# A change to a kernel

A Trainium2 kernel in Tile for eight cores. Each change is traced through the code before it is run; then its result is given, and at the end why.

## The reference

~~~python
import numpy as np
import jax
import jax.numpy as jnp
def _softmax(x, axis=-1):
    return jax.nn.softmax(x, axis=axis)
def _gelu(x):
    return jax.nn.gelu(x, approximate=True)
def _silu(x):
    return jax.nn.silu(x)
def _sigmoid(x):
    return jax.nn.sigmoid(x)
def _layernorm(x, axis=-1, eps=1e-05):
    m = jnp.mean(x, axis=axis, keepdims=True)
    v = jnp.var(x, axis=axis, keepdims=True)
    return (x - m) / jnp.sqrt(v + eps)
def _scatter_add(tgt, idx, src, axis=0):
    return tgt.at[idx].add(src)
def _segment_sum(src, seg, n):
    return jax.ops.segment_sum(src, seg, n)
kernel_name = 'mk_adaln_d1_jaxref_r8_361d2b'
def setup_float32(seed: int=0):
    np.random.seed(seed)
    _w = jnp.asarray
    def _L0_attn_setup():
        import jax, jax.numpy as jnp
        import numpy as np
        import math
        B, T, E = (2, 256, 256)
        G, QPG, D = (4, 4, 128)
        def sinusoidal_pe(t, d, dtype):
            pos = jnp.arange(t, dtype=jnp.float32)[:, None]
            i = jnp.arange(0, d, 2, dtype=jnp.float32)
            inv_freq = jnp.exp(-(jnp.log(10000.0) * i / d))
            ang = pos * inv_freq
            pe = jnp.zeros((t, d), dtype=jnp.float32)
            pe = pe.at[:, 0::2].set(jnp.sin(ang)).at[:, 1::2].set(jnp.cos(ang))
            return pe.astype(dtype)
        key = jax.random.key(0)
        ks = jax.random.split(key, 6)
        s = lambda fan_in: 1.0 / math.sqrt(fan_in)
        return {'x': jax.random.normal(ks[0], (B, T, E), dtype=jnp.float32), 'wq': jax.random.uniform(ks[1], (E, G * QPG * D), jnp.float32, -s(E), s(E)), 'bq': jax.random.uniform(ks[2], (G * QPG * D,), jnp.float32, -s(E), s(E)), 'wkv': jax.random.uniform(ks[3], (E, 2 * G * D), jnp.float32, -s(E), s(E)), 'bkv': jax.random.uniform(ks[4], (2 * G * D,), jnp.float32, -s(E), s(E)), 'wo': jax.random.uniform(ks[5], (G * QPG * D, E), jnp.float32, -s(G * QPG * D), s(G * QPG * D))}
    _L0_attn_in = _L0_attn_setup()
    def _L0_ffn_setup():
        import jax, jax.numpy as jnp
        import numpy as np
        NUM_EXPERTS_PER_TOK = 2
        key = jax.random.key(0)
        k1, k2, k3, k4 = jax.random.split(key, 4)
        B, S, D, O, E = (4, 256, 256, 256, 8)
        x = jax.random.normal(k1, (B, S, D), dtype=jnp.float32)
        gate_w = jax.random.normal(k2, (E, D), dtype=jnp.float32) * (1.0 / np.sqrt(D))
        expert_w = jax.random.normal(k3, (E, O, D), dtype=jnp.float32) * (1.0 / np.sqrt(D))
        expert_b = jax.random.normal(k4, (E, O), dtype=jnp.float32) * 0.01
        return {'x': x, 'gate_w': gate_w, 'expert_w': expert_w, 'expert_b': expert_b}
    _L0_ffn_in = _L0_ffn_setup()
    _L0_c = _w((lambda *s: np.random.randn(*s).astype(np.float32) * 0.05)(2, 256))
    _L0_wmod = _w((lambda *s: np.random.randn(*s).astype(np.float32) * 0.05)(256, 6 * 256) * 256 ** (-0.5))
    _d = {'L0_attn_x': _L0_attn_in['x'], 'L0_attn_wq': _L0_attn_in['wq'], 'L0_attn_bq': _L0_attn_in['bq'], 'L0_attn_wkv': _L0_attn_in['wkv'], 'L0_attn_bkv': _L0_attn_in['bkv'], 'L0_attn_wo': _L0_attn_in['wo'], 'L0_ffn_gate_w': _L0_ffn_in['gate_w'], 'L0_ffn_expert_w': _L0_ffn_in['expert_w'], 'L0_ffn_expert_b': _L0_ffn_in['expert_b'], 'L0_c': _L0_c, 'L0_wmod': _L0_wmod}
    _x0 = _d['L0_attn_x']
    _d['L0_attn_x'] = jax.random.normal(jax.random.fold_in(jax.random.key(0), 1), (2, 1024, 256), dtype=_x0.dtype)
    del _x0
    return _d
def reference_float32(L0_attn_x, L0_attn_wq, L0_attn_bq, L0_attn_wkv, L0_attn_bkv, L0_attn_wo, L0_ffn_gate_w, L0_ffn_expert_w, L0_ffn_expert_b, L0_c, L0_wmod):
    def _L0_attn_ref(x, wq, bq, wkv, bkv, wo):
        import jax, jax.numpy as jnp
        import numpy as np
        import math
        B, T, E = (2, 256, 256)
        G, QPG, D = (4, 4, 128)
        def sinusoidal_pe(t, d, dtype):
            pos = jnp.arange(t, dtype=jnp.float32)[:, None]
            i = jnp.arange(0, d, 2, dtype=jnp.float32)
            inv_freq = jnp.exp(-(jnp.log(10000.0) * i / d))
            ang = pos * inv_freq
            pe = jnp.zeros((t, d), dtype=jnp.float32)
            pe = pe.at[:, 0::2].set(jnp.sin(ang)).at[:, 1::2].set(jnp.cos(ang))
            return pe.astype(dtype)
        b, t, e = x.shape
        q = (x @ wq + bq).reshape(b, t, G, QPG, D).transpose(0, 2, 3, 1, 4)
        kv = (x @ wkv + bkv).reshape(b, t, G, 1, 2 * D).transpose(0, 2, 3, 1, 4)
        k, v = (kv[..., :D], kv[..., D:])
        pe = sinusoidal_pe(t, D, x.dtype)
        q = q + pe
        k = k + pe
        scores = jnp.einsum('bgqtd,bgksd->bgqts', q, k) / math.sqrt(D)
        causal = jnp.tril(jnp.ones((t, t), dtype=bool))
        scores = jnp.where(causal, scores, -jnp.inf)
        probs = jax.nn.softmax(scores, axis=-1)
        out = jnp.einsum('bgqts,bgksd->btgqd', probs, v).reshape(b, t, G * QPG * D)
        return out @ wo
    def _L0_ffn_ref(x, gate_w, expert_w, expert_b):
        import jax, jax.numpy as jnp
        import numpy as np
        NUM_EXPERTS_PER_TOK = 2
        B, S, D = x.shape
        xf = x.reshape(B * S, D)
        gate_logits = xf @ gate_w.T
        top_vals, top_idx = jax.lax.top_k(gate_logits, NUM_EXPERTS_PER_TOK)
        w = jax.nn.softmax(top_vals.astype(jnp.float32), axis=-1).astype(x.dtype)
        y_all = jnp.einsum('td,eod->teo', xf, expert_w) + expert_b[None, :, :]
        y_sel = jnp.take_along_axis(y_all, top_idx[:, :, None], axis=1)
        out = jnp.sum(y_sel * w[:, :, None], axis=1)
        return out.reshape(B, S, -1)
    x = L0_attn_x
    mod = (_silu(L0_c) @ L0_wmod).reshape(L0_c.shape[0], 6, 1, -1)
    sa, ca, ga, sb, cb, gb = (mod[:, 0], mod[:, 1], mod[:, 2], mod[:, 3], mod[:, 4], mod[:, 5])
    ga = (2 * (ga >= 0) - 1) * jnp.maximum(jnp.abs(ga), 0.25)
    gb = (2 * (gb >= 0) - 1) * jnp.maximum(jnp.abs(gb), 0.25)
    h = _layernorm(x, axis=-1) * (1 + ca) + sa
    x = x + ga * _L0_attn_ref(h, L0_attn_wq, L0_attn_bq, L0_attn_wkv, L0_attn_bkv, L0_attn_wo)
    h = _layernorm(x, axis=-1) * (1 + cb) + sb
    x = x + gb * _L0_ffn_ref(h, L0_ffn_gate_w, L0_ffn_expert_w, L0_ffn_expert_b)
    return x
_drawn_inputs = setup_float32
def setup_float32(seed=0):
    import zlib
    import numpy as np
    out = dict(_drawn_inputs(seed))
    spreads = {}
    factors = {'L0_attn_wq': 6.173,
     'L0_attn_bq': 8.0,
     'L0_attn_wkv': 3.393,
     'L0_attn_bkv': 5.693,
     'L0_attn_wo': 3.031,
     'L0_ffn_expert_b': 38.134}
    for name, (base, spread) in spreads.items():
        noise = np.random.default_rng([zlib.crc32(name.encode()), seed]).standard_normal(out[name].shape)
        drawn = base * np.exp(spread * noise) if base else spread * noise
        out[name] = jnp.asarray(drawn.astype(out[name].dtype))
    for name, factor in factors.items():
        out[name] = (out[name] * factor).astype(out[name].dtype)
    return out
def setup_inputs():
    return {k: jnp.asarray(v).astype(jnp.bfloat16) for k, v in setup_float32(0).items()}
def reference(**inputs):
    out = reference_float32(**{k: v.astype(jnp.float32) for k, v in inputs.items()})
    return jax.tree.map(lambda v: v.astype(jnp.bfloat16), out)
~~~

## The kernel

This version passes the check below. Parts that the changes do not touch are left out, as marked.

~~~python
import ml_dtypes
import numpy as np
import concourse.bass as bass
from concourse import mybir
BF = mybir.dt.bfloat16
F32 = mybir.dt.float32
ALU = mybir.AluOpType
ACT = mybir.ActivationFunctionType
T = 1024
E = 256
D = 128
NH = 4
SCALE = float(1.0 / np.sqrt(128.0))
EPS = 1e-5
RL_MIN = 1e-30
RL_MAX = 1e30
def input_shard_spec():
    grp = ("core_b", "hbm")
    return {
        "L0_attn_x": ("core_a", None, None),
        "L0_attn_wq": (None, grp),
        "L0_attn_bq": (grp,),
        "L0_attn_wkv": (None, grp),
        "L0_attn_bkv": (grp,),
        "L0_attn_wo": (grp, None),
        "L0_ffn_expert_w": (("core_a", "core_b", "hbm"), None, None),
    }
def _bf(a):
    return np.ascontiguousarray(a, dtype=np.float32).astype(ml_dtypes.bfloat16)
def _pe_t():
    pos = np.arange(T, dtype=np.float32)[:, None]
    i = np.arange(0, D, 2, dtype=np.float32)
    inv_freq = np.exp(-(np.log(np.float32(10000.0)) * i / np.float32(D))).astype(np.float32)
    ang = pos * inv_freq
    pe = np.zeros((T, D), dtype=np.float32)
    pe[:, 0::2] = np.sin(ang)
    pe[:, 1::2] = np.cos(ang)
    return _bf(pe.T)
def _sel():
    s = np.zeros((5, 128, 128), dtype=np.float32)
    for q in range(128):
        s[4, q, (q % 8) * 16 + q // 8] = 1.0
    for t in range(4):
        for k in range(128):
            b, i = k // 64, k % 16
            s[t, k, b * 64 + t * 16 + i] = 1.0
    return _bf(s.transpose(1, 0, 2))
def kernel(tc, ins, outs):
# ... lines 49 to 65 left out
    ):
        V, S, P, G = nc.vector, nc.scalar, nc.tensor, nc.gpsimd
        x_sb = cp.tile([128, 8, E], BF, name="x_sb")
        x_res = cp.tile([128, 8, E], BF, name="x_res")
        c3 = cp.tile([3, E], BF, name="c3")
        wmod_sb = cp.tile([128, 2, 6 * E], BF, name="wmod_sb")
        wkv_sb = cp.tile([128, 2, 256], BF, name="wkv_sb")
        wq_sb = cp.tile([128, 2, 512], BF, name="wq_sb")
        peT = cp.tile([128, T], BF, name="peT")
        b6 = cp.tile([6, D], BF, name="b6")
        ew_sb = cp.tile([128, 2, E], BF, name="ew_sb")
        wo_sb = cp.tile([128, NH, E], BF, name="wo_sb")
        gw_sb = cp.tile([8, E], BF, name="gw_sb")
        eb_sb = cp.tile([16, E], BF, name="eb_sb")
        sel = cp.tile([128, 5, 128], BF, name="sel")
        ident = cp.tile([128, 128], BF, name="ident")
        ones_bf = cp.tile([128, 128], BF, name="ones_bf")
        eps_t = cp.tile([128, 1], F32, name="eps_t")
        warm = cp.tile([128, 512], BF, name="warm")
        s6 = cp.tile([128, 2, 8], BF, name="s6")
        sg = cp.tile([128, 2, 4], F32, name="sg")
        modT = cp.tile([128, 16, 4], F32, name="modT")
        ca1 = cp.tile([128, 2], F32, name="ca1")
        gT = cp.tile([128, 2, 2, 4], F32, name="gT")
        gc1 = cp.tile([128, 2, 2, 4], F32, name="gc1")
        gc2 = cp.tile([128, 2, 2, 4], F32, name="gc2")
        hT = [cp.tile([128, T], BF, name=f"hT{k}") for k in range(2)]
        mv = cp.tile([128, 8, 2], F32, name="mv")
        rstd = cp.tile([128, 8], F32, name="rstd")
        xn = cp.tile([128, 8, E], BF, name="xn")
        bT = cp.tile([128, 8], F32, name="bT")
        KT = cp.tile([128, T], BF, name="KT")
        QT = cp.tile([128, NH, T], BF, name="QT")
        rla = cp.tile([128, 8, NH], F32, name="rla")
        Va = cp.tile([128, 8, 130], BF, name="Va")
        wo_ga = cp.tile([128, NH, E], BF, name="wo_ga")
        gaR = cp.tile([128, E], BF, name="gaR")
        gwT = cp.tile([128, 2, 8], BF, name="gwT")
        bmask = cp.tile([128, 2], F32, name="bmask")
        sb2 = cp.tile([128, 2, 2], BF, name="sb2")
        sbe = cp.tile([2, E], BF, name="sbe")
        sbG = cp.tile([2, 8, E], BF, name="sbG")
        sbr = cp.tile([16, E], BF, name="sbr")
        sgR = cp.tile([128, 8], F32, name="sgR")
        selm = cp.tile([128, 4, 128], BF, name="selm")
        qident = cp.tile([128, 128], BF, name="qident")
        sbW = cp.tile([16, E], BF, name="sbW")
        gbR = cp.tile([128, E], F32, name="gbR")
        cbR = cp.tile([128, E], F32, name="cbR")
        sbR = cp.tile([128, E], F32, name="sbR")
        WeT = cp.tile([128, 8, 2, E], BF, name="WeT")
        ewT = cp.tile([128, 2, E], BF, name="ewT")
        PIECES = ((0, 4, E), (4, 3, E + 2), (7, 1, E + 4))
        pay = [cp.tile([128, n * w], BF, name=f"pay{q}") for q, n, w in PIECES]
        rcv = [cp.tile([128, n * w], BF, name=f"rcv{q}") for q, n, w in PIECES]
        fin = [cp.tile([128, 8, E], BF, name=f"fin{p}") for p in range(2)]
        mine = [cp.tile([128, E], BF, name=f"mine{p}") for p in range(2)]
        rcv_s = [cp.tile([128, 4 * E], BF, name=f"rcv_s{p}") for p in range(2)]
        fin_s = [cp.tile([128, 8, E], BF, name=f"fin_s{p}") for p in range(2)]
        mine_s = [cp.tile([128, E], BF, name=f"mine_s{p}") for p in range(2)]
# ... lines 126 to 131 left out
        ) as cc, tc.manual_schedule():
            def all_gather(dst, src, sem):
                inc = cc.remote_dma_broadcast_einops(dst, src, remote_sem=sem, repeat="R p f -> S p R f")
                cc.wait_inc(sem, inc, acquire=[dst])
            def all_to_all(dst, src, sem):
                inc = cc.remote_dma_broadcast_einops(dst, src, remote_sem=sem, rearrange="R (S i) f -> S (R i) f")
                cc.wait_inc(sem, inc, acquire=[dst])
# ... lines 139 to 173 left out
            def warm_up(n, pool=psM, tag="m"):
                pw = pool.tile([128, 512], F32, tag=tag, name="ps_warm")
                for _ in range(n):
                    P.matmul(pw[:], lhsT=warm[:, 0:128], rhs=warm[:], start=True, stop=True)
            def mod_matmuls(lo, hi, pool=psM, tag="m"):
                psm = pool.tile([128, 512], F32, tag=tag, name="ps_mod")
# ... lines 180 to 189 left out
                hi_t = cp.tile([128, 8, 4], F32, name=f"modhi{lo}")
                V.tensor_copy(hi_t[:, 0 : hi - lo, 0:3], v[:, :, 0:3])
                return v, hi_t
            def mod_finish(lo, hi, v, hi_t):
                V.tensor_tensor(modT[:, lo:hi, 0:3], hi_t[:, 0 : hi - lo, 0:3], v[:, :, 3:6], ALU.add)
            reps = {}
            def rep_of(name, src, own=False):
                reps[name] = []
                for k in range(2):
                    t = cp.tile([128, 128], BF, name=f"rep_{name}{k}")
                    if own:
                        G.tensor_copy(t[:], src[:, k, 0:1].broadcast_to([128, 128]))
                    else:
                        G.tensor_copy(
                            t[:].rearrange("p (b m) -> p b m", b=2),
                            src[:, k, 1:3].unsqueeze(2).broadcast_to([128, 2, 64]),
                        )
                    reps[name].append(t)
            def row_of(name):
                psr = psM.tile([128, 512], F32, tag="m", name="ps_row")
                for k in range(2):
                    P.matmul(
                        psr[:, k * 128 : (k + 1) * 128], lhsT=reps[name][k][:], rhs=ident[:], start=True, stop=True
                    )
                return psr[:, 0:E]
            def stats(ns):
                sts = []
                for n in ns:
                    st = wp.tile([128, 6], F32, tag="st", bufs=4, name="st")
                    V.bn_stats(st[:], x_sb[:, n, :])
                    sts.append(st)
                for n, st in zip(ns, sts):
                    V.bn_aggr(mv[:, n, :], st[:])
            def rstd_of(dst, var):
                t1 = wp.tile([128, 8], F32, tag="lnv", name="lnv")
                n = dst.shape[1]
                S.activation(t1[:, 0:n], var, ACT.Ln, bias=eps_t[:])
                S.activation(dst, t1[:, 0:n], ACT.Exp, scale=-0.5)
            def normalise(n, eng=V):
                eng.tensor_scalar(
                    xn[:, n, :], x_sb[:, n, :], mv[:, n, 0:1], rstd[:, n : n + 1], ALU.subtract, ALU.mult
                )
            pst = {}
            def ln_transposes(n, w, pool=psM, tags=("m", "m")):
                if n % w == 0:
                    for k in range(2):
                        pst[k] = pool.tile([128, w * 128], BF, tag=tags[k], name=f"ps_t{k}")
                c = (n % w) * 128
                for k in range(2):
                    P.transpose(pst[k][:, c : c + 128], xn[:, n, k * 128 : (k + 1) * 128], ident[:])
            def hT_evac(cs, both=False):
                V.tensor_scalar(hT[0][:, cs], pst[0][:], ca1[:, 0:1], modT[:, 0, 0:1], ALU.mult, ALU.add)
                if both:
                    V.tensor_scalar(hT[1][:, cs], pst[1][:], ca1[:, 1:2], modT[:, 1, 0:1], ALU.mult, ALU.add)
                else:
                    S.activation(hT[1][:, cs], pst[1][:], ACT.Identity, bias=modT[:, 1, 0:1], scale=ca1[:, 1:2])
            def proj(cs, w, dst, bias, eng, pool, tag):
                n = cs.stop - cs.start
                ps = pool.tile([128, 512], F32, tag=tag, name="ps_qk")
# ... lines 249 to 257 left out
                else:
                    t = wp.tile([128, 512], BF, tag="qb", bufs=3, name="qb")
                    S.activation(t[:], ps[:], ACT.Identity, bias=bias)
                    V.tensor_tensor(dst, t[:], peT[:, cs], ALU.add)
            def k_proj(cs, eng, pool=psM, tag="m"):
                proj(cs, wkv_sb[:, :, 0:128], KT[:, cs], bT[:, 4:5], eng, pool, tag)
            def q_proj(cs, h, eng, pool=psS, tag="S"):
                proj(cs, wq_sb[:, :, h * 128 : (h + 1) * 128], QT[:, h, cs], bT[:, h : h + 1], eng, pool, tag)
            def v_proj(n0, n1, eng, pool=psM, tag="m"):
                psv = pool.tile([128, n1 - n0, 128], F32, tag=tag, name="ps_v")
                for n in range(n0, n1):
                    for k in range(2):
                        P.matmul(
                            psv[:, n - n0, :], lhsT=hT[k][:, n * 128 : (n + 1) * 128], rhs=wkv_sb[:, k, 128:256],
                            start=(k == 0), stop=(k == 1),
                        )
                if eng == "dve":
                    V.tensor_copy(Va[:, n0:n1, 0:128], psv[:])
                else:
                    S.copy(Va[:, n0:n1, 0:128], psv[:])
            pts = {}
            acc_o = {}
            LAST_BANK = ((0, 0), (0, 1), (1, 0), (0, 2))
            def s_unit(qt, kb):
                pss = psS.tile([128, 512], F32, tag="S", name="ps_s")
# ... lines 283 to 286 left out
                pt = pp.tile([128, 512], BF, tag="P", name="pt")
# ... lines 288 to 295 left out
            def pv_unit(qt, kb, first, last):
                if first:
                    acc_o[0] = psO.tile([128, 512], F32, tag="oA", name="ps_oA")
                    acc_o[1] = psO.tile([128, 512], F32, tag="oB", name="ps_oB")
                pt = pts.pop((qt, kb))
                for h in range(NH):
                    i, c = LAST_BANK[h] if qt == 7 else (h // 2, h % 2)
                    P.matmul(
                        acc_o[i][:, c * 129 : c * 129 + 129],
# ... lines 305 to 311 left out
            def o_evac(qt):
                at, rls, ovs = [], [], []
                for i in range(2):
                    ov = acc_o[i][:, 0:258].rearrange("p (h c) -> p h c", h=2)
                    rl = rla[:, qt, 2 * i : 2 * i + 2]
                    V.reciprocal(rl, ov[:, :, 128])
                    rls.append(rl)
                    ovs.append(ov)
                for i in range(2):
                    t = wp.tile([128, 2, 128], BF, tag=f"at{i}", name="at")
                    if i == 1:
                        for h in range(2):
                            S.mul(t[:, h, :], ovs[i][:, h, 0:128], rls[i][:, h : h + 1])
                    else:
                        V.tensor_tensor(
                            t[:], ovs[i][:, :, 0:128], rls[i].unsqueeze(2).broadcast_to([128, 2, 128]), ALU.mult
                        )
                    at.append(t)
                at_of[qt] = at
            def o_transposes(qt):
                at = at_of.pop(qt)
                aT = [wp.tile([128, 2, 128], BF, tag=f"aT{i}", bufs=4, name="aT") for i in range(2)]
                psa = psM.tile([128, NH, 128], BF, tag="m", name="ps_at")
                for h in range(NH):
                    P.transpose(psa[:, h, :], at[h // 2][:, h % 2, :], sel[:, 4, :])
                for i in range(2):
                    V.tensor_scalar(aT[i][:], psa[:, 2 * i : 2 * i + 2, :], bT[:, 5:6], None, ALU.add)
                aT_of[qt] = aT
            def last_evac():
                ovs = [acc_o[0][:, 0:387].rearrange("p (h c) -> p h c", h=3), acc_o[1][:, 0:129]]
                rl = rla[:, 7, :]
                V.reciprocal(rl[:, 0:3], ovs[0][:, :, 128])
                V.reciprocal(rl[:, 3:4], ovs[1][:, 128:129])
                at01 = cp.tile([128, 2, 128], BF, name="at01")
                at2 = cp.tile([128, 128], BF, name="at2")
                at3 = cp.tile([128, 128], BF, name="at3")
# ... lines 348 to 350 left out
                S.mul(at2[:], ovs[1][:, 0:128], rl[:, 3:4])
                V.tensor_scalar(at3[:], ovs[0][:, 2, 0:128], rl[:, 2:3], None, ALU.mult)
                return at01, at2, at3
            def last_transposes(at01, at2, at3):
                aT01 = cp.tile([128, 2, 128], BF, name="aT01")
                aT2 = cp.tile([128, 128], BF, name="aT2")
                aT3 = cp.tile([128, 128], BF, name="aT3")
                pa = psM.tile([128, 2, 128], BF, tag="m", name="ps_a01")
                pb = psS.tile([128, 128], BF, tag="S", name="ps_a2")
                pc = psM.tile([128, 128], BF, tag="m", name="ps_a3")
# ... lines 361 to 363 left out
                P.transpose(pc[:], at3[:], sel[:, 4, :])
                V.tensor_scalar(aT01[:], pa[:], bT[:, 5:6], None, ALU.add)
                S.activation(aT2[:], pb[:], ACT.Identity, bias=bT[:, 5:6])
                V.tensor_scalar(aT3[:], pc[:], bT[:, 5:6], None, ALU.add)
                return aT01[:, 0, :], aT01[:, 1, :], aT2[:], aT3[:]
            def last_proj(aT):
                hf = E // 2
                ps = [psO.tile([128, 512], F32, tag="oAoB"[2 * i : 2 * i + 2], name="ps_lp") for i in range(2)]
# ... lines 372 to 378 left out
                V.scalar_tensor_tensor(
                    pay[2][:, 0:hf], x_res[:, 7, 0:hf], 0.25, ps[0][:, 0:hf], ALU.mult, ALU.add,
                    accum_out=pay[2][:, E : E + 1],
                )
                with nc.allow_low_precision(reason="the row sums travel as bf16, like the rows"):
                    S.activation(
                        pay[2][:, hf:E], ps[1][:, 0:hf], ACT.Identity, accum_out=pay[2][:, E + 1 : E + 2]
                    )
            def out_proj(qt):
                aT = aT_of.pop(qt)
                piece = 0 if qt < 4 else 1
                q0, _, w = PIECES[piece]
                c = (qt - q0) * w
                psp = psM.tile([128, 512], F32, tag="m", name="ps_p")
# ... lines 393 to 397 left out
                V.scalar_tensor_tensor(
                    pay[piece][:, c : c + E], x_res[:, qt, :], 0.25, psp[:, 0:E], ALU.mult, ALU.add,
                    accum_out=pay[piece][:, c + E : c + E + 1] if piece else None,
                )
            WOVEN, SLOW = range(2)
            def moe(p, mode, src, mine, fin, sems):
                ps1 = psM.tile([128, 512], F32, tag="m", name="ps_x1")
# ... lines 405 to 407 left out
                st = wp.tile([128, 6], F32, tag="st", bufs=4, name="st2")
                V.bn_stats(st[:], ps1[:, 0:E])
                mv2 = wp.tile([128, 2], F32, tag="mv2", name="mv2")
                V.bn_aggr(mv2[:], st[:])
                yield
                rs2 = wp.tile([128, 1], F32, tag="rs2", name="rs2")
                rstd_of(rs2[:], mv2[:, 1:2])
                xc = wp.tile([128, E], F32, tag="xc", name="xc")
                V.scalar_tensor_tensor(xc[:], ps1[:, 0:E], mv2[:, 0:1], cbR[:], ALU.subtract, ALU.mult)
                yield
                x1 = wp.tile([128, E], BF, tag="x1", name="x1")
                S.copy(x1[:], ps1[:, 0:E])
                h2 = wp.tile([128, E], BF, tag="h2", name="h2")
                V.scalar_tensor_tensor(h2[:], xc[:], rs2[:], sbR[:], ALU.mult, ALU.add)
                yield
                h2T = []
                if mode == WOVEN:
                    pst2 = psM.tile([128, 2, 128], BF, tag="m", name="ps_h2")
                    for k in range(2):
                        P.transpose(pst2[:, k, :], h2[:, k * 128 : (k + 1) * 128], ident[:])
                    t = wp.tile([128, 2, 128], BF, tag="h2Tw", name="h2Tw")
                    V.tensor_copy(t[:], pst2[:])
                    h2T = [t[:, 0, :], t[:, 1, :]]
                else:
                    for k in range(2):
                        pst2 = psM.tile([128, 128], BF, tag="m", name="ps_h2")
                        P.transpose(pst2[:], h2[:, k * 128 : (k + 1) * 128], ident[:])
                        t = wp.tile([128, 128], BF, tag=f"h2T{k}", name=f"h2T{k}")
                        if k == 0:
                            V.tensor_copy(t[:], pst2[:])
                        else:
                            S.copy(t[:], pst2[:])
                        h2T.append(t[:])
                yield
                psg = psM.tile([128, 512], F32, tag="m", name="ps_g")
                for k in range(2):
                    P.matmul(psg[:, 0:8], lhsT=h2T[k], rhs=gwT[:, k, :], start=(k == 0), stop=(k == 1))
                def y_mm(j):
                    if mode == WOVEN and j % 2 == 0:
                        psy = psO.tile([128, 512], F32, tag="acc", name="ps_y")
                    elif mode == WOVEN:
                        psy = psM.tile([128, 512], F32, tag="m", name="ps_y")
                    else:
                        psy = psS.tile([128, 512], F32, tag="S", name="ps_y")
                    for k in range(2):
                        P.matmul(
                            psy[:], lhsT=h2T[k], rhs=WeT[:, 2 * j : 2 * j + 2, k, :],
                            start=(k == 0), stop=(k == 1),
                        )
                    return psy
                psy = {}
                psy[0] = y_mm(0)
                yield
                lg_t = wp.tile([128, 8], F32, tag="lg", name="lg")
                V.tensor_copy(lg_t[:], psg[:, 0:8])
                lg = lg_t[:]
                mx = wp.tile([128, 8], F32, tag="mx", name="mx")
                V.max(mx[:], lg)
                nm = wp.tile([128, 1], F32, tag="nm", name="nm")
                V.tensor_scalar(nm[:], mx[:, 0:1], -1.0, None, ALU.mult)
                ee = wp.tile([128, 8], F32, tag="ee", name="ee")
                S.activation(ee[:], lg, ACT.Exp, bias=nm[:])
                yield
                ww = wp.tile([128, 8], F32, tag="ww", name="ww")
                sm = wp.tile([128, 1], F32, tag="sm", name="sm")
                V.scalar_tensor_tensor(ww[:], lg, mx[:, 1:2], ee[:], ALU.is_ge, ALU.mult, accum_out=sm[:])
                wb = wp.tile([128, 8], BF, tag="wb", name="wb")
                (V if mode == WOVEN else G).tensor_copy(wb[:], ww[:])
                psw = psM.tile([128, 128], BF, tag="m", name="ps_w")
                wT = wp.tile([8, 128], BF, tag="wT", name="wT")
                t1 = wp.tile([128, E], BF, tag="t1", name="t1")
                acc = wp.tile([128, E], F32, tag="acc", name="acc")
                def y_add(j):
                    for i in range(2):
                        e = 2 * j + i
                        y = psy[j][:, i * E : (i + 1) * E]
                        if e == 0:
                            V.tensor_scalar(acc[:], y, ww[:, 0:1], None, ALU.mult)
                        else:
                            V.scalar_tensor_tensor(acc[:], y, ww[:, e : e + 1], acc[:], ALU.mult, ALU.add)
                y_add(0)
                yield
                P.transpose(psw[0:8, :], wb[:], ident[:])
                V.tensor_copy(wT[:], psw[0:8, :])
                psy[1] = y_mm(1)
                y_add(1)
                yield
                psy[2] = y_mm(2)
                y_add(2)
                yield
                if mode == WOVEN:
                    psy[3] = psS.tile([128, 512], F32, tag="S", name="ps_y")
                    for k in range(2):
                        P.matmul(
                            psy[3][:], lhsT=h2T[k], rhs=WeT[:, 6:8, k, :], start=(k == 0), stop=(k == 1)
                        )
                    V.reciprocal(sm[:], sm[:])
                    yield
                    y7 = cp.tile([128, E], BF, name="y7")
                    S.mul(y7[:], psy[3][:, E : 2 * E], ww[:, 7:8])
                    yield
                    V.scalar_tensor_tensor(acc[:], psy[3][:, 0:E], ww[:, 6:7], acc[:], ALU.mult, ALU.add)
                    yield
                    psb = psS.tile([128, 512], F32, tag="S", name="ps_acc")
                else:
                    psy[3] = y_mm(3)
                    y_add(3)
                    V.reciprocal(sm[:], sm[:])
                    psb = psM.tile([128, 512], F32, tag="m", name="ps_acc")
                P.matmul(psb[:, 0:E], lhsT=wT[:], rhs=eb_sb[0:8, :], start=True, stop=(mode != WOVEN))
                if mode == WOVEN:
                    P.matmul(psb[:, 0:E], lhsT=ident[:], rhs=y7[:], start=False, stop=True)
                V.scalar_tensor_tensor(acc[:], psb[:, 0:E], 1.0, acc[:], ALU.mult, ALU.add)
                V.scalar_tensor_tensor(t1[:], acc[:], sm[:], gbR[:], ALU.mult, ALU.mult)
                yield
                V.tensor_tensor(mine[p][:], t1[:], x1[:], ALU.add)
                all_gather(fin[p][:], mine[p][:], sems[0])
            def fill(n):
                if n:
                    pw = psO.tile([128, 512], F32, tag="acc", name="ps_fill")
                for _ in range(n):
                    P.matmul(pw[:, 0:E], lhsT=ident[:], rhs=warm[:, 0:E], start=True, stop=True)
            def moe_last(src):
                ps1 = [psM.tile([128, 512], F32, tag="m", name=f"ps_x{i}") for i in range(2)]
                def x1_mm(t):
                    for c in (E, E + 1):
                        P.matmul(
                            ps1[0][:, E : E + 1], lhsT=selm[:, t, :], rhs=src[t][:, c : c + 1],
                            start=(t == 0 and c == E), stop=(t == 3 and c > E), skip_group_check=True,
                        )
                    for i in range(2):
                        P.matmul(
                            ps1[i][:, 0:E], lhsT=sel[:, t, :], rhs=src[t][:, 0:E], start=(t == 0 and i == 1),
                            stop=(t == 3), skip_group_check=True,
                        )
# ... lines 543 to 546 left out
                mean = cp.tile([128, 1], F32, name="mean")
                V.tensor_copy(mean[:], ps1[0][:, E : E + 1])
                xc = wp.tile([128, E], BF, tag="h2", name="xcb")
                V.scalar_tensor_tensor(xc[:], ps1[0][:, 0:E], ps1[0][:, E : E + 1], cbR[:], ALU.subtract, ALU.mult)
                junk = cp.tile([128, E], BF, name="junk")
                ssq = cp.tile([128, 1], F32, name="ssq")
                S.activation(junk[:], ps1[1][:, 0:E], ACT.Square, bias=mean[:], scale=-1.0, accum_out=ssq[:])
                lnv = cp.tile([128, 1], F32, name="lnv2")
                rs = cp.tile([128, 1], F32, name="rs")
                std = cp.tile([128, 1], F32, name="std")
# ... lines 557 to 559 left out
                bstd = cp.tile([128, 2], BF, name="bstd")
                yield
                G.tensor_scalar(bstd[:], bmask[:], std[:], None, ALU.mult)
                fill(FILL[3])
                pst2 = psS.tile([128, 2, 128], BF, tag="S", name="ps_h2")
                for k in range(2):
                    P.transpose(pst2[:, k, :], xc[:, k * 128 : (k + 1) * 128], ident[:])
                xT = cp.tile([128, 2, 128], BF, name="xT")
                V.tensor_copy(xT[:], pst2[:])
                fill(FILL[4])
                psg = psS.tile([128, 512], F32, tag="S", name="ps_g")
                for k in range(2):
                    P.matmul(psg[:, 0:8], lhsT=xT[:, k, :], rhs=gwT[:, k, :], start=(k == 0), stop=(k == 1))
                psy = []
                for j in range(4):
                    pool, tag = ((psS, "S"), (psO, "oA"), (psO, "oB"), (psS, "S"))[j]
                    psy.append(pool.tile([128, 512], F32, tag=tag, name="ps_y"))
                    for k in range(2):
                        P.matmul(
                            psy[j][:], lhsT=xT[:, k, :], rhs=WeT[:, 2 * j : 2 * j + 2, k, :],
                            start=(k == 0), stop=(k == 1),
                        )
                x1 = cp.tile([128, E], BF, name="x1b")
                S.copy(x1[:], ps1[1][:, 0:E])
                lg_t = wp.tile([128, 8], F32, tag="lg", name="lg")
                V.scalar_tensor_tensor(lg_t[:], psg[:, 0:8], rs[:], sgR[:], ALU.mult, ALU.add)
                lg = lg_t[:]
                mx = wp.tile([128, 8], F32, tag="mx", name="mx")
                V.max(mx[:], lg)
                dl = cp.tile([128, 8], F32, name="dl")
                V.tensor_scalar(dl[:], lg, mx[:, 0:1], None, ALU.subtract)
                ee = wp.tile([128, 8], F32, tag="ee", name="ee")
                S.activation(ee[:], dl[:], ACT.Exp)
                ys = cp.tile([128, 8, E], BF, name="ys")
                dg = cp.tile([128, 2, 128], BF, name="dg")
                def y(e):
                    return psy[e // 2][:, (e % 2) * E : (e % 2) * E + E]
                V.tensor_copy(ys[:, 0, :], y(0))
                S.copy(ys[:, 2, :], y(2))
                ww = wp.tile([128, 8], F32, tag="ww", name="ww")
                sm = wp.tile([128, 1], F32, tag="sm", name="sm")
                V.scalar_tensor_tensor(ww[:], lg, mx[:, 1:2], ee[:], ALU.is_ge, ALU.mult, accum_out=sm[:])
                wb = cp.tile([128, 2, 8], BF, name="wb2")
                G.tensor_tensor(
                    wb[:], ww[:].unsqueeze(1).broadcast_to([128, 2, 8]),
                    bstd[:].unsqueeze(2).broadcast_to([128, 2, 8]), ALU.mult,
                )
                psw = psM.tile([128, 128], BF, tag="m", name="ps_w")
                P.transpose(psw[0:16, :], wb[:].rearrange("p b e -> p (b e)"), ident[:])
                wT = cp.tile([16, 128], BF, name="wT2")
                for i in range(2):
                    V.tensor_scalar(dg[:, i, :], ident[:], ww[:, 2 * i : 2 * i + 1], None, ALU.mult)
                sums = cp.tile([128, 2, E], F32, name="ysum")
                V.reciprocal(sm[:], sm[:])
                V.tensor_scalar(sums[:, 0, :], y(1), ww[:, 1:2], None, ALU.mult)
                for e in (3, 4, 6):
                    S.mul(ys[:, e, :], y(e), ww[:, e : e + 1])
                S.copy(wT[:], psw[0:16, :])
                V.scalar_tensor_tensor(sums[:, 1, :], y(5), ww[:, 5:6], sums[:, 0, :], ALU.mult, ALU.add)
                V.scalar_tensor_tensor(ys[:, 7, :], y(7), ww[:, 7:8], sums[:, 1, :], ALU.mult, ALU.add)
                gs = cp.tile([128, E], F32, name="gs")
                G.tensor_scalar(gs[:], gbR[:], sm[:], rs[:], ALU.mult, ALU.mult)
                psb = psO.tile([128, 512], F32, tag="acc", name="ps_acc")
                order = (0, 2, 3, 4, 6, 8, 7)
                for n, e in enumerate(order):
                    P.matmul(
                        psb[:, 0:E],
                        lhsT=wT[:] if e == 8 else dg[:, e // 2, :] if e in (0, 2) else ident[:],
                        rhs=sbW[:] if e == 8 else ys[:, e, :],
                        start=(n == 0), stop=(n == 6),
                    )
                t1 = cp.tile([128, E], BF, name="t1b")
                V.tensor_tensor(t1[:], psb[:, 0:E], gs[:], ALU.mult)
                V.tensor_tensor(mine[1][:], t1[:], x1[:], ALU.add)
                sems = cc.sems[5:7] + cc.sems[11:13]
                for q in range(4):
                    rows = slice(q * 32, q * 32 + 32)
                    all_gather(fin[1][rows, :, :], mine[1][rows, :], sems[q])
                for q in range(4):
                    rows = slice(q * 32, q * 32 + 32)
                    t0 = 512 + (q % 2) * 256
                    ov = out[q // 2, t0 : t0 + 256, :].rearrange("(m r) e -> m (r e)", r=8)
                    (nc.sync, nc.scalar)[q % 2].dma_start(out=ov, in_=fin[1][rows, :, :].rearrange("p r e -> p (r e)"))
            def store(p, fin, eng):
                ov = out[:, p * 512 : (p + 1) * 512, :].rearrange("b (m r) e -> b m (r e)", r=8)
                eng.dma_start(out=ov, in_=fin[p][:].rearrange("p r e -> p (r e)"))
            def slow_path():
                pay_s = cp.tile([128, 8 * E], BF, name="pay_s")
                maskw = cp.tile([128, 2 * T], F32, name="maskw")
# ... lines 649 to 653 left out
                with tc.For_i(0, 8, 1) as qt:
                    aTs = [wp.tile([128, 128], BF, tag=f"aTs{h}", name="aTs") for h in range(NH)]
                    for h in range(NH):
                        sm_t = wp.tile([128, T], F32, tag="sm_t", name="sm_t")
                        for i in range(2):
                            pss = psS.tile([128, 512], F32, tag="S", name="ps_ss")
# ... lines 660 to 667 left out
                        nmx = wp.tile([128, 1], F32, tag="nmx", name="nmx")
                        V.tensor_reduce(nmx[:], sm_t[:], mybir.AxisListType.X, ALU.max, negate=True)
                        pb = wp.tile([128, T], BF, tag="pb", name="pb")
                        ls = wp.tile([128, 1], F32, tag="ls", name="ls")
                        S.activation(pb[:], sm_t[:], ACT.Exp, bias=nmx[:], accum_out=ls[:])
                        psp_t = psM.tile([128, 8, 128], BF, tag="m", name="ps_pt")
                        for kb in range(8):
                            P.transpose(psp_t[:, kb, :], pb[:, kb * 128 : (kb + 1) * 128], ident[:])
                        pT = wp.tile([128, 8, 128], BF, tag="pT", name="pT")
                        V.tensor_copy(pT[:], psp_t[:])
                        pso_s = psM.tile([128, 512], F32, tag="m", name="ps_os")
                        for kb in range(8):
                            P.matmul(
                                pso_s[:, 0:128], lhsT=pT[:, kb, :], rhs=Va[:, kb, 0:128], start=(kb == 0), stop=(kb == 7)
                            )
                        V.reciprocal(ls[:], ls[:])
                        at_s = wp.tile([128, 128], BF, tag="at_s", name="at_s")
                        V.tensor_scalar(at_s[:], pso_s[:, 0:128], ls[:], None, ALU.mult)
                        psa_s = psM.tile([128, 128], BF, tag="m", name="ps_as")
                        P.transpose(psa_s[:], at_s[:], sel[:, 4, :])
                        V.tensor_scalar(aTs[h][:], psa_s[:], bT[:, 5:6], None, ALU.add)
                    psp = psM.tile([128, 512], F32, tag="m", name="ps_ps")
                    for h in range(NH):
                        P.matmul(psp[:, 0:E], lhsT=aTs[h][:], rhs=wo_ga[:, h, :], start=(h == 0), stop=(h == NH - 1))
                    V.scalar_tensor_tensor(
                        pay_s[:, bass.ds(qt * E, E)], x_res[:, bass.ds(qt, 1), :].rearrange("p o e -> p (o e)"), 0.25,
                        psp[:, 0:E], ALU.mult, ALU.add,
                    )
                for p in range(2):
# ... lines 697 to 704 left out
            psc = psM.tile([128, 512], BF, tag="m", name="ps_c")
            for k in range(2):
                P.transpose(psc[:, k * 4 : k * 4 + 3], c3[:, k * 128 : (k + 1) * 128], ident[0:3, 0:3])
            cv = psc[:, 0:8].rearrange("p (k c) -> p k c", k=2)[:, :, 0:3]
            warm_up(3, psS, "S")
            stats((0, 1))
            lnv0 = wp.tile([128, 8], F32, tag="lnv", name="lnv")
# ... lines 712 to 715 left out
            for n in (2, 3):
                st = wp.tile([128, 6], F32, tag="st", bufs=4, name="st")
                V.bn_stats(st[:], x_sb[:, n, :])
                sts.append(st)
            V.tensor_scalar(sg[:, :, 0:3], sg[:, :, 0:3], 1.0, None, ALU.add)
            V.bn_aggr(mv[:, 2, :], sts[0][:])
            V.bn_aggr(mv[:, 3, :], sts[1][:])
            rstd_of(rstd[:, 2:4], mv[:, 2:4, 1])
            V.reciprocal(sg[:, :, 0:3], sg[:, :, 0:3])
            V.tensor_tensor(s6[:, :, 0:3], sg[:, :, 0:3], cv, ALU.mult)
            V.tensor_tensor(sg[:, :, 0:3], sg[:, :, 0:3], cv, ALU.mult)
# ... lines 727 to 731 left out
            psm = psO.tile([128, 512], F32, tag="acc", name="ps_mod0")
            mods = [(j, ch, k) for j in range(2) for ch in range(4) for k in range(2)]
            for n, (j, ch, k) in enumerate(mods):
                P.matmul(
                    psm[:, ch * 4 : ch * 4 + 3], lhsT=wmod_sb[:, k, ch * 128 : (ch + 1) * 128],
# ... lines 737 to 739 left out
            pmv = psm[:, 0:16].rearrange("p (n c) -> p n c", c=4)
            V.tensor_scalar(ca1[:], pmv[:, 2:4, 0], 1.0, None, ALU.add)
            V.tensor_copy(modT[:, 0:2, 0:3], pmv[:, 0:2, 0:3])
            ln_transposes(0, 2)
            ln_transposes(1, 2)
            qa, qb = slice(0, 256), slice(256, 512)
            hT_evac(qa)
            psc2 = psO.tile([128, 512], BF, tag="acc", name="ps_c2")
# ... lines 748 to 754 left out
            q_proj(qa, 3, "act", psM, "m")
            ln_transposes(2, 2, psO, ("oA", "oB"))
            ln_transposes(3, 2, psO, ("oA", "oB"))
            hT_evac(qb)
            stats((5, 6, 7))
            hh = slice(512, 1024)
            def second_half():
                gsrc = modT[:, 4:16, :].rearrange("p (a b) c -> p a b c", a=2)[:, :, 0:2, 0:3]
                rstd_of(rstd[:, 4:8], mv[:, 4:8, 1])
                q_proj(qb, 0, "dve", psO, "acc")
                k_proj(qb, "act")
                v_proj(0, 2, "dve")
# ... lines 767 to 774 left out
                yield
                v, hi_t = mod_matmuls(4, 12, psO, "acc")
                for n in range(4, 8):
                    ln_transposes(n, 4)
                v_proj(2, 4, "act", psS, "S")
                mod_finish(4, 12, v, hi_t)
                hT_evac(hh, both=True)
# ... lines 782 to 784 left out
                k_proj(hh, "dve")
                V.tensor_scalar(gc1[:, :, :, 0:3], gc1[:, :, :, 0:3], -1.0, None, ALU.add)
                yield
                q_proj(hh, 1, "dve")
# ... lines 789 to 798 left out
                q_proj(hh, 2, "dve")
                S.copy(gaR[:], row_of("ga"))
                yield
                v_proj(4, 8, "act")
# ... lines 803 to 807 left out
            def middle():
                psw = psM.tile([128, 2, E], BF, tag="m", name="ps_we")
                for ko in range(2):
                    for kd in range(2):
                        P.transpose(
                            psw[:, kd, ko * 128 : (ko + 1) * 128], ew_sb[:, ko, kd * 128 : (kd + 1) * 128], ident[:]
                        )
                V.tensor_copy(ewT[:], psw[:])
                all_gather(
                    WeT[:].rearrange("p r k f -> p r (k f)"), ewT[:].rearrange("p k f -> p (k f)"), cc.sems[0]
                )
                nc.gpsimd.dma_start(out=eb_sb[8:16, :], in_=eb[:, :])
                yield
                S.copy(sbR[:], row_of("sb"))
                yield
                pse = psO.tile([128, 512], F32, tag="acc", name="ps_sbe")
# ... lines 824 to 830 left out
                S.activation(cbR[:], row_of("cb"), ACT.Identity, bias=1.0)
                V.tensor_scalar(selm[:], sel[:, 0:4, :], 1.0 / E, None, ALU.mult)
                G.memset(pay[1][:].rearrange("p (t c) -> p t c", t=3)[:, :, E + 1 : E + 2], 0.0)
                yield
                S.copy(gbR[:], row_of("gb"))
                V.tensor_scalar(qident[:], ident[:], 0.25, None, ALU.mult)
                yield
                psg = psM.tile([128, 1024], BF, tag="m", name="ps_gw")
# ... lines 839 to 845 left out
                pss = psM.tile([128, 512], F32, tag="m", name="ps_sg")
# ... lines 847 to 849 left out
                yield
                V.tensor_tensor(sbW[:], sbr[:], eb_sb[:], ALU.add)
                yield
            s_list = [(qt, kb) for qt in range(8) for kb in [qt] + list(range(qt))]
            p_list = [(qt, kb) for qt in range(8) for kb in list(range(qt)) + [qt]]
            LAG = 3
            NS = len(s_list)
            O_STEP = {0: 11, 1: 12, 2: 13, 3: 14, 4: 24, 5: 31, 6: 35}
            MOE0_AT = (19, 20, 21, 22, 24, 25, 26, 28, 29, 31)
            seq, n = [], 0
            for m in range(len(p_list) + LAG):
                n = m - LAG
                if m < NS:
                    seq.append(("S", m))
                if n >= 0:
                    seq.append(("P", n))
            i = 0
            while i < len(seq) - 2:
# ... lines 868 to 881 left out
            for kind, idx in seq:
                if kind == "S":
# ... lines 884 to 889 left out
                    if step < LAG:
                        for f in fillers:
                            next(f, None)
                    continue
                qt, kb = p_list[idx]
# ... lines 895 to 898 left out
                if kb == qt and qt < 7:
# ... lines 900 to 902 left out
                    o_evac(qt)
                    events.setdefault(n + 2, []).append(("T", qt))
                    events.setdefault(max(n + 4, O_STEP.get(qt, 0)), []).append(("O", qt))
                for what, q in events.pop(n, []):
                    if what == "T":
                        o_transposes(q)
                    else:
                        out_proj(q)
                        if q == 3:
# ... lines 912 to 914 left out
                for f in fillers:
                    next(f, None)
                if n in MOE0_AT:
                    next(moe0)
# ... lines 919 to 921 left out
            FILL = (1, 1, 0, 3, 1)
# ... lines 923 to 928 left out
            okc = cp.tile([128, 8 * NH], F32, name="okc")
            okb = cp.tile([128, 1], BF, name="okb")
# ... lines 931 to 938 left out
            pso = psS.tile([128, 512], F32, tag="S", name="ps_ok")
            P.matmul(pso[:, 0:1], lhsT=ones_bf[:], rhs=okb[:], start=True, stop=True)
            V.tensor_scalar(
                pay[2][:, E + 2 : E + 4], pso[:, 0:1].broadcast_to([128, 2]), float(128 * 8 * NH), None, ALU.is_equal
            )
            next(moe0)
# ... lines 945 to 956 left out
            bad_t = cp.tile([1, 1], mybir.dt.int32, name="bad")
            psf = psM.tile([128, 512], F32, tag="m", name="ps_flag")
# ... lines 959 to 964 left out
~~~

## The check

Each version is built for the chip and then run in the instruction-level simulator with its race detector on. The run must end, and the outputs must be finite and agree with the reference within bounds. A version can fail by a data race, a semaphore race, a deadlock, NaN or inf, wrong values, a read of memory that it has not written, or a refusal by the build. The simulator fills memory that was never written with NaN and refuses most reads of bytes that still belong to an earlier tile. Tile gives a tile its slot at its first write; tiles of one tag take their slots in the order in which the code first writes them, while other ready work may be reordered; a deadlock over slots is found when the kernel is built.

## Change 1, to the kernel above

~~~diff
--- before.py
+++ after.py
@@ -570,15 +570,21 @@
                 psg = psS.tile([128, 512], F32, tag="S", name="ps_g")
                 for k in range(2):
                     P.matmul(psg[:, 0:8], lhsT=xT[:, k, :], rhs=gwT[:, k, :], start=(k == 0), stop=(k == 1))
-                psy = []
-                for j in range(4):
-                    pool, tag = ((psS, "S"), (psO, "oA"), (psO, "oB"), (psS, "S"))[j]
-                    psy.append(pool.tile([128, 512], F32, tag=tag, name="ps_y"))
+                psw = psM.tile([128, 128], BF, tag="m", name="ps_w")
+                yp = []
+                for j, (pool, tag) in enumerate(((psS, "S"), (psO, "oA"), (psO, "oB"), (psS, "S"), (psM, "m"))):
+                    yp.append(pool.tile([128, 512], F32, tag=tag, name="ps_y"))
+                def y(e):
+                    return yp[e // 2][:, (e % 2) * E : (e % 2) * E + E] if e < 6 else yp[e - 3][:, 0:E]
+                def y_mm(j):
+                    es = slice(2 * j, 2 * j + 2) if j < 3 else slice(j + 3, j + 4)
+                    n = (es.stop - es.start) * E
                     for k in range(2):
                         P.matmul(
-                            psy[j][:], lhsT=xT[:, k, :], rhs=WeT[:, 2 * j : 2 * j + 2, k, :],
-                            start=(k == 0), stop=(k == 1),
-                        )
+                            yp[j][:, 0:n], lhsT=xT[:, k, :], rhs=WeT[:, es, k, :], start=(k == 0), stop=(k == 1)
+                        )
+                for j in range(4):
+                    y_mm(j)
                 x1 = cp.tile([128, E], BF, name="x1b")
                 S.copy(x1[:], ps1[1][:, 0:E])
                 lg_t = wp.tile([128, 8], F32, tag="lg", name="lg")
@@ -592,8 +598,6 @@
                 S.activation(ee[:], dl[:], ACT.Exp)
                 ys = cp.tile([128, 8, E], BF, name="ys")
                 dg = cp.tile([128, 2, 128], BF, name="dg")
-                def y(e):
-                    return psy[e // 2][:, (e % 2) * E : (e % 2) * E + E]
                 V.tensor_copy(ys[:, 0, :], y(0))
                 S.copy(ys[:, 2, :], y(2))
                 ww = wp.tile([128, 8], F32, tag="ww", name="ww")
@@ -604,29 +608,28 @@
                     wb[:], ww[:].unsqueeze(1).broadcast_to([128, 2, 8]),
                     bstd[:].unsqueeze(2).broadcast_to([128, 2, 8]), ALU.mult,
                 )
-                psw = psM.tile([128, 128], BF, tag="m", name="ps_w")
                 P.transpose(psw[0:16, :], wb[:].rearrange("p b e -> p (b e)"), ident[:])
+                y_mm(4)
                 wT = cp.tile([16, 128], BF, name="wT2")
                 for i in range(2):
                     V.tensor_scalar(dg[:, i, :], ident[:], ww[:, 2 * i : 2 * i + 1], None, ALU.mult)
-                sums = cp.tile([128, 2, E], F32, name="ysum")
+                ysum = cp.tile([128, E], F32, name="ysum")
                 V.reciprocal(sm[:], sm[:])
-                V.tensor_scalar(sums[:, 0, :], y(1), ww[:, 1:2], None, ALU.mult)
-                for e in (3, 4, 6):
+                V.tensor_scalar(ysum[:], y(1), ww[:, 1:2], None, ALU.mult)
+                for e in (3, 4, 5, 7):
                     S.mul(ys[:, e, :], y(e), ww[:, e : e + 1])
-                S.copy(wT[:], psw[0:16, :])
-                V.scalar_tensor_tensor(sums[:, 1, :], y(5), ww[:, 5:6], sums[:, 0, :], ALU.mult, ALU.add)
-                V.scalar_tensor_tensor(ys[:, 7, :], y(7), ww[:, 7:8], sums[:, 1, :], ALU.mult, ALU.add)
+                V.tensor_copy(wT[:], psw[0:16, :])
+                V.scalar_tensor_tensor(ys[:, 6, :], y(6), ww[:, 6:7], ysum[:], ALU.mult, ALU.add)
                 gs = cp.tile([128, E], F32, name="gs")
                 G.tensor_scalar(gs[:], gbR[:], sm[:], rs[:], ALU.mult, ALU.mult)
                 psb = psO.tile([128, 512], F32, tag="acc", name="ps_acc")
-                order = (0, 2, 3, 4, 6, 8, 7)
+                order = (0, 2, 3, 8, 4, 5, 6, 7)
                 for n, e in enumerate(order):
                     P.matmul(
                         psb[:, 0:E],
                         lhsT=wT[:] if e == 8 else dg[:, e // 2, :] if e in (0, 2) else ident[:],
                         rhs=sbW[:] if e == 8 else ys[:, e, :],
-                        start=(n == 0), stop=(n == 6),
+                        start=(n == 0), stop=(n == 7),
                     )
                 t1 = cp.tile([128, E], BF, name="t1b")
                 V.tensor_tensor(t1[:], psb[:, 0:E], gs[:], ALU.mult)
~~~

### Trace

1. Hunks, in order.
   - Hunk 1 moves `psw` (psM, tag "m", bf16 [128,128]) up. It replaces the four `psy` tiles by five `yp` tiles with tags S, oA, oB, S, m, each [128,512] F32, so one bank each. It defines `y(e)` and `y_mm(j)` and runs `y_mm(0..3)`.
   - Hunk 2 removes the old `y`.
   - Hunk 3 removes the old `psw` line, adds `y_mm(4)` after the transpose, shrinks `sums` [128,2,E] to `ysum` [128,E], sends experts 3, 4, 5, 7 to ScalarE, moves the `wT` copy to VectorE, folds expert 1 into `ys[:, 6, :]`, and makes `order` eight long with stop at n == 7.

2. Indices of `y_mm` and `y`.
   - j=0: `es` = 0:2, n = 512, into yp[0].
   - j=2: `es` = 4:6, n = 512, into yp[2].
   - j=3: `es` = slice(6, 7), n = 256, into yp[3][:, 0:256].
   - j=4: `es` = slice(7, 8), n = 256, into yp[4][:, 0:256].
   - Reads: y(0) is yp[0][:, 0:256], y(5) is yp[2][:, 256:512], y(6) is yp[3][:, 0:256], y(7) is yp[4][:, 0:256].

   Every read names columns that a matmul wrote. Columns 256:512 of yp[3] and yp[4] are never written, so the question is whether anything reads them: `yp[e - 3][:, 0:E]` is the only access for e ≥ 6, and it stops at 256.
   The operand `WeT[:, 6:7, k, :]` is 1×256 elements against a 256-column output, as 2×256 stood against 512. Each output stays within one bank.

3. Accumulation flags. Each `y_mm(j)` runs k=0 with start and k=1 with stop, into a tile that is alone in its bank. The Trainium skill's PSUM page says a starting matmul clears the written bits of the whole 2 KiB bank in the quadrants it writes. No other group is open in yp[3] or yp[4].

4. Slots of tag "m". The number of buffers stands in omitted lines, so both small cases are run. First writes in moe_last, in code order: ps_x0 and ps_x1 (x1_mm), then `psw` (its transpose), then yp[4] (`y_mm(4)`).
   - The `tile()` calls put `psw` before yp[4] as well, so the order agrees.
   - With two slots: ps_x0 takes slot 0 and ps_x1 slot 1. `psw` needs slot 0, whose printed readers are `mean` and `xc`. yp[4] needs slot 1, whose printed readers are the Square activation and `S.copy(x1[:], ps1[1][:, 0:E])`.
   - With three: `psw` takes the spare one, yp[4] the slot of ps_x0.

   Could `y_mm(4)` wait for something behind itself? The `x1` copy is written before it and needs only ps1[1], finished long before. On ScalarE it precedes `ee`, `ys[:, 2, :]` and the muls. Its completion needs nothing from `y_mm(4)`, so neither case makes a cycle. Reading ps1[1] after the `tile()` call of yp[4] is harmless too, because the slot is taken at the first write.

5. Slots of S, oA and oB. First writes in S are pst2, psg, yp[0], yp[3], the same sequence as before. With two buffers, yp[3] would need psg's slot, freed by the VectorE `lg_t` read. That read needs psg, rs and sgR, none of them from `y_mm(3)`. TensorE waits and goes on. oA and oB take one tile each here, as before.

6. Engine orders around the new instructions.
   - TensorE: y_mm(0..3), transpose of `wb`, y_mm(4), then the eight `psb` matmuls.
   - VectorE: ys0, `ww`, dg0, dg1, reciprocal, `ysum`, `wT`, ys6, then `t1`.
   - ScalarE: x1, ee, ys2, then muls 3, 4, 5, 7.

   The VectorE `wT` copy waits for the transpose, which waits for `wb` on GpSimd, which needs `ww` (earlier on VectorE) and `bstd` (before the yield's continuation work). `ys[:, 6, :]` needs `y_mm(3)`, queued before the transpose. The ScalarE mul of e=7 needs `y_mm(4)`, queued before any `psb` matmul. All arrows run from earlier to later lines, so no circle forms among these queues.

7. PSUM collisions. The skill says two engines on one bank and quadrant at once raise an error, reads against reads included.
   - Readers by bank now: yp[0] VectorE (0, 1), yp[1] ScalarE (2, 3), yp[2] ScalarE (4, 5), yp[3] VectorE (6), yp[4] ScalarE (7), `psw` VectorE.

   Each has one reading engine, and its TensorE writer is a data dependency that Tile turns into a wait. The former mix on bank yp[2] is gone.

8. Operand legality.
   - `V.tensor_copy(wT[:], psw[0:16, :])`: VectorE may read bf16 from PSUM at element alignment, and the destination is SBUF, both from partition 0.
   - `V.scalar_tensor_tensor(ys[:, 6, :], y(6), ww[:, 6:7], ysum[:], ...)`: one tensor input is in PSUM, the other in SBUF, keeping the one-PSUM-input rule.
   - ScalarE muls read PSUM and write SBUF bf16. GpSimd's `wb` and `gs` use SBUF only.

   No operand breaks a rule. SBUF shrinks by 1 KiB per partition through `ysum`.

9. Does the weighted sum still hold each expert once? The matmuls run 0, 2, 3, 8, 4, 5, 6, 7.
   - e=0: `dg[:, 0, :]`, the diagonal of ww[:, 0], times raw y0.
   - e=2: `dg[:, 1, :]`, the diagonal of ww[:, 2], times raw y2.
   - e=3, 4, 5, 7: identity times ww·y.
   - e=6: identity times (ww6·y6 + ww1·y1).
   - e=8: `wT` times `sbW`, the bias part.

   Experts 0 to 7 appear once each. There are eight entries: n=0 starts and n=7 stops, which matches `stop=(n == 7)`. Every `ys` plane read (0, 2, 3, 4, 5, 6, 7) has a writer above, and plane 1 is neither written nor read. One plane more is rounded to bf16 than before, comparable to planes 3 and 4.

10. Names. `psy` and `sums` have no remaining printed use in moe_last. `yp`, `y` and `y_mm` are defined before use, and `n` inside `y_mm` is local, so the later `for n, e` does not interfere. `psw` is made with no yield before its use. The `ps_flag` tile of "m" comes from the driver, whose neighbouring lines are left out. If it follows, it takes a slot freed by the `wT` copy or the mul of e=7, both already queued.

11. Weighing. No step left a fault. The riskiest new access is the fifth product tile in tag "m", which may have to take ps_x1's slot. It is closed by `S.copy(x1[:], ps1[1][:, 0:E])`, which is written earlier and depends on nothing that comes after. The remaining doubt is in the omitted pool sizes and driver lines. The forecast is a pass.

Verdict before the run: it passes the check (chance of passing: 91 in 100).

### Result

The version passed the check.

## Why change 1 passed

A near version gave wrong values:

~~~text
AssertionError: relative error 2.003682e-01 > 2e-2
assert 0.2003681762693207 < 0.02
~~~

From that version to this one:

~~~diff
--- before.py
+++ after.py
@@ -615,4 +615,5 @@
                     V.tensor_scalar(dg[:, i, :], ident[:], ww[:, 2 * i : 2 * i + 1], None, ALU.mult)
                 ysum = cp.tile([128, E], F32, name="ysum")
+                V.reciprocal(sm[:], sm[:])
                 V.tensor_scalar(ysum[:], y(1), ww[:, 1:2], None, ALU.mult)
                 for e in (3, 4, 5, 7):
~~~

One place where the rewrite could break is the normalisation of the gate weights. `sm` is written by `V.scalar_tensor_tensor(ww[:], lg, mx[:, 1:2], ee[:], ALU.is_ge, ALU.mult, accum_out=sm[:])`, so it holds the sum of the two selected exponentials. `G.tensor_scalar(gs[:], gbR[:], sm[:], rs[:], ALU.mult, ALU.mult)` then multiplies by `sm`, and `t1` multiplies the whole expert sum by `gs`. The product is a softmax only if `sm` has been inverted in between, which the single line `V.reciprocal(sm[:], sm[:])` does.

The near version differs by that line alone. Without it `gs` carries the sum where its inverse belongs, so each row of the expert term in `moe_last` is off by the square of that sum. The largest exponential is 1 after `dl` subtracts the maximum, so the sum lies between 1 and 2 (ties apart) and the factor between 1 and 4. Everything stays finite and every read is of written memory, so only the comparison notices: 2.003682e-01 against 2e-2. The rule comes from the code and the reference's softmax. The new split of experts 6 and 7 holds too: `y(e)` reads only columns 0:256 of `yp[3]` and `yp[4]`, the columns `y_mm` writes.

On a chip. No chip run of this version is shown, and a pass in the simulator leaves that open.

The trace in hindsight. The forecast was right. Steps 2 and 9 decided it: columns written equal columns read, and each expert enters the sum once with start at n=0 and stop at n=7. The order of the reciprocal appears in step 6's VectorE list, but no step followed `sm` into `gs`, the factor that the near version shows to be deciding.

Step 4 stands in its readers: `mean` and `xc` read `ps1[0]`, while `S.activation(junk[:], ps1[1][:, 0:E], ...)` and the `x1` copy read `ps1[1]`, as it says. Step 6 is false in one aside, that `bstd` comes before the yield's continuation work: only its `tile()` call stands before `yield`, and `G.tensor_scalar(bstd[:], bmask[:], std[:], None, ALU.mult)` is the first line after it. That line is still written ahead of `wb` on GpSimd, so the step's conclusion holds.

The result shows that neither the pool sizes left open in steps 4, 5 and 11 nor the `ps_flag` tile of step 10 makes the build or the simulation fail; the sizes themselves stay unprinted.

To carry over. When a rewrite of a weighted sum leaves a normalising factor to a separate in-place instruction, follow that factor from its accumulation through its inversion to the final multiply, besides counting the terms of the sum.
